# A change to a kernel

A Trainium2 kernel in Tile for eight cores. Each change is traced through the code before it is run; then its result is given, and at the end why.

## The inputs

From the reference program:

~~~python
kernel_name = 'mk_macaron_d1_jaxref_r4_bab598'
_drawn_inputs = setup_float32
def setup_float32(seed: int=0):
    np.random.seed(seed)
    _w = jnp.asarray
    def _L0_attn_setup():
        import jax, jax.numpy as jnp
        import numpy as np
        import math
        HIDDEN = 512
        NUM_HEADS = 16
        HEAD_SIZE = HIDDEN // NUM_HEADS
        BATCH = 2
        SEQ = 512
        key = jax.random.key(0)
        k_x, k_wq, k_bq, k_wo, k_bo = jax.random.split(key, 5)
        scale_in = 1.0 / math.sqrt(HIDDEN)
        return {'x': jax.random.normal(k_x, (BATCH, SEQ, HIDDEN), dtype=jnp.float32), 'Wqkv': jax.random.normal(k_wq, (HIDDEN, 3 * HIDDEN), dtype=jnp.float32) * scale_in, 'bqkv': jax.random.normal(k_bq, (3 * HIDDEN,), dtype=jnp.float32) * 0.01, 'Wo': jax.random.normal(k_wo, (HIDDEN, HIDDEN), dtype=jnp.float32) * scale_in, 'bo': jax.random.normal(k_bo, (HIDDEN,), dtype=jnp.float32) * 0.01}
    _L0_attn_in = _L0_attn_setup()
    def _L0_ffn_setup():
        import jax, jax.numpy as jnp
        import numpy as np
        B, S, D_IN, D_OUT = (4, 512, 512, 512)
        EPS = 1e-10
        key = jax.random.key(0)
        kx, kw, kb = jax.random.split(key, 3)
        x = jax.random.normal(kx, (B, S, D_IN), dtype=jnp.float32)
        weight = jax.random.normal(kw, (D_OUT, D_IN), dtype=jnp.float32) * 0.02
        bias = jax.random.normal(kb, (D_OUT,), dtype=jnp.float32) * 0.02
        return {'x': x, 'weight': weight, 'bias': bias}
    _L0_ffn_in = _L0_ffn_setup()
    _d = {'L0_attn_x': _L0_attn_in['x'], 'L0_attn_Wqkv': _L0_attn_in['Wqkv'], 'L0_attn_bqkv': _L0_attn_in['bqkv'], 'L0_attn_Wo': _L0_attn_in['Wo'], 'L0_attn_bo': _L0_attn_in['bo'], 'L0_ffn_weight': _L0_ffn_in['weight'], 'L0_ffn_bias': _L0_ffn_in['bias']}
    _x0 = _d['L0_attn_x']
    _d['L0_attn_x'] = jax.random.normal(jax.random.fold_in(jax.random.key(0), 1), (4, 1024, 512), dtype=_x0.dtype)
    del _x0
    return _d
def setup_float32(seed=0):
    import zlib
    import numpy as np
    out = dict(_drawn_inputs(seed))
    spreads = {}
    factors = {'L0_attn_bqkv': 5.845, 'L0_attn_bo': 5.996}
    for name, (base, spread) in spreads.items():
        noise = np.random.default_rng([zlib.crc32(name.encode()), seed]).standard_normal(out[name].shape)
        drawn = base * np.exp(spread * noise) if base else spread * noise
        out[name] = jnp.asarray(drawn.astype(out[name].dtype))
    for name, factor in factors.items():
        out[name] = (out[name] * factor).astype(out[name].dtype)
    return out
def setup_inputs():
    return {k: jnp.asarray(v).astype(jnp.bfloat16) for k, v in setup_float32(0).items()}
~~~

## The kernel

This version passes the check below. Lines that stand in the diff are not repeated here, as marked.

~~~python
import math
from concourse import bass, mybir
from concourse.libnrt import (
    PhysicalAddress,
    get_dma_mask_from_physical,
    logical_to_physical_core_id,
)
BF = mybir.dt.bfloat16
F32 = mybir.dt.float32
I32 = mybir.dt.int32
ACTF = mybir.ActivationFunctionType
ALU = mybir.AluOpType
AX = mybir.AxisListType
ENG = mybir.EngineType
D = 512
H = 16
HD = 32
VW = HD + 1
T = 4
LN_EPS = 1e-5
# ... lines 21 to 26 stand in the diff
    pa = PhysicalAddress.from_phys(phys)
    return pa, get_dma_mask_from_physical(arm.pa.phys, phys)
def kernel(tc, ins, outs):
    nc = tc.nc
    x_d = ins["L0_attn_x"]
    wqkv_d = ins["L0_attn_Wqkv"]
    bqkv_d = ins["L0_attn_bqkv"]
    wo_d = ins["L0_attn_Wo"]
    bo_d = ins["L0_attn_bo"]
    wf_d = ins["L0_ffn_weight"]
    bf_d = ins["L0_ffn_bias"]
    out_d = outs[0]
# ... lines 39 to 44 stand in the diff
        warm = cp.tile([128, 1], F32, name="warm")
        nc.vector.memset(warm[:], 0.0)
        ones_bf = cp.tile([128, D], BF, name="ones_bf")
        nc.vector.memset(ones_bf[:], 1.0)
        ones_f = cp.tile([128, 128], F32, name="ones_f")
        nc.vector.memset(ones_f[:], 1.0)
        wf = cp.tile([128, 4, D], BF, name="wf")
        for a in range(2):
            nc.scalar.dma_start(
                out=wf[:, 2 * a:2 * a + 2],
                in_=wf_d.rearrange("(a p) i -> p a i", p=128)[:, 2 * a:2 * a + 2],
            )
        nc.scalar.activation(warm[:], warm[:], ACTF.Exp)
        pid = nc.sync.partition_id()
        xs = cp.tile([128, T, D], BF, name="xs")
        xsrc = x_d.rearrange("(b) (t i g) d -> b g i t d", g=2, i=128)
        xmine = xsrc[bass.ds(pid // 2, 1), bass.ds(pid % 2, 1)].squeeze(0).squeeze(0)
        nc.sync.dma_start(out=xs[:, 0], in_=xmine[:, 0])
        nc.sync.dma_start(out=xs[:, 1:4], in_=xmine[:, 1:4])
        bfr = cp.tile([128, D], BF, name="bfr")
        nc.sync.dma_start(out=bfr[:], in_=bf_d[:].unsqueeze(0).broadcast_to([128, D]))
        wq = cp.tile([128, 4, 3 * D], BF, name="wq")
        wqv = wqkv_d.rearrange("(a p) n -> p a n", p=128)
        nc.sync.dma_start(out=wq[:, :, D:2 * D], in_=wqv[:, :, D:2 * D])
        bq12 = cp.tile([12, 128], BF, name="bq12")
        nc.sync.dma_start(out=bq12[:], in_=bqkv_d.rearrange("(f p) -> f p", p=128))
        for s in (2, 0):
            nc.sync.dma_start(out=wq[:, :, s * D:(s + 1) * D], in_=wqv[:, :, s * D:(s + 1) * D])
        bor = cp.tile([128, D], BF, name="bor")
        wo = cp.tile([128, 4, D], BF, name="wo")
        nc.sync.dma_start(out=wo[:], in_=wo_d.rearrange("(a p) n -> p a n", p=128))
        nc.sync.dma_start(out=bor[:], in_=bo_d[:].unsqueeze(0).broadcast_to([128, D]))
        ident = cp.tile([128, 128], BF, name="ident")
        nc.gpsimd.affine_select(
            out=ident[:], in_=ones_bf[:, 0:128], pattern=[[-1, 128]], compare_op=ALU.is_equal,
            fill=0.0, base=0, channel_multiplier=1,
        )
        masks = cp.tile([128, 2, 2, 64], BF, name="masks")
        for g in range(2):
            for lo, blk, own in ((0, 0, False), (64, 0, True), (0, 1, True), (64, 1, False)):
                nc.gpsimd.affine_select(
                    out=masks[lo:lo + 64, g, blk], in_=ones_bf[lo:lo + 64, 0:64],
                    pattern=[[1, 64]], compare_op=ALU.is_ge, fill=0.0,
                    base=0 if own else g - 1, channel_multiplier=-1,
                )
        ppid = nc.gpsimd.partition_id()
        mask = cp.tile([128, 1, 2, 64], BF, name="mask")
        nc.gpsimd.tensor_copy(out=mask[:], in_=masks[:, bass.ds(ppid % 2, 1)])
        kb = [cp.tile([128, 4, 4, 64], BF, name=f"kb{t}") for t in range(T)]
        vb = [cp.tile([128, 2, H, VW], BF, name=f"vb{t}") for t in range(T)]
        qz = [cp.tile([128, 4, 4, 128], BF, name=f"qz{t}") for t in range(T)]
        ga = [cp.tile([128, 8, D], BF, name=f"ga{t}") for t in range(T)]
        NPT = 4
        pts = [cp.tile([128, 2, 4, 128], BF, name=f"pt{i}") for i in range(NPT)]
        pds = [cp.tile([128, 64 + 1024], BF, name=f"pd{i}") for i in range(NPT)]
        def zero(ap):
            nc.gpsimd.memset(ap.bitcast(F32), 0.0)
        for t in range(T):
            nc.gpsimd.memset(vb[t][0:64, 0, :, HD:VW], 1.0)
            nc.gpsimd.memset(vb[t][64:128, 1, :, HD:VW], 1.0)
# ... lines 105 to 154 stand in the diff
                nc.tensor.matmul(dummy[:], lhsT=ones_bf[:, 0:128], rhs=ones_bf[:], start=True, stop=True)
        keep_warm(6)
        asum = cp.tile([128, 4], F32, name="asum")
        wr = cp.tile([128, 4, 4, 128], BF, name="wr")
        wtT = cp.tile([128, 4, D], BF, name="wtT")
        for a in range(4):
            tp = ps.tile([128, 4, 128], BF, name="tp", tag="mm")
            for i in range(4):
                nc.tensor.transpose(tp[:, i], wf[:, a, i * 128:(i + 1) * 128], ident[:])
            if a != 1:
                nc.vector.tensor_reduce(
                    out=asum[:, a:a + 1], in_=wf[:, a], axis=AX.X, op=ALU.add,
                    apply_absolute_value=True,
                )
            else:
# ... lines 170 to 179 stand in the diff
        inv_n = 1.0 / (D * D)
        nc.vector.tensor_scalar(thr[:, 0:1], scl[:], scalar1=0.5 * inv_n, scalar2=0.5 * W_EPS, op0=ALU.mult, op1=ALU.add)
        nc.vector.tensor_scalar(thr[:, 1:2], scl[:], scalar1=-0.5 * inv_n, scalar2=-0.5 * W_EPS, op0=ALU.mult, op1=ALU.add)
# ... lines 183 to 208 stand in the diff
            sems=3 * T,
        ) as cc:
            ksem, vsem, gsem = cc.sems[0:T], cc.sems[T:2 * T], cc.sems[2 * T:3 * T]
            def to_peer(sem, moves):
                inc = 0
                for arm in tc.SwitchCoreId([ENG.Pool]):
                    pa, mask_ = _target(arm, arm.logical % 8 ^ 1)
                    inc = mask_.bit_count() * len(moves)
                    for dst, src in moves:
                        cc.remote_dma(
                            dst, src, remote_sem=sem, pid=pa.pnc, routing_id=pa.rid,
                            dma_engine_mask=mask_,
# ... lines 221 to 382 stand in the diff
                        pa, m = _target(arm, 0)
                        cc.remote_dma(
# ... lines 385 to 391 stand in the diff
                for arm in tc.SwitchCoreId([ENG.SP]):
                    if arm.logical % 8 == 0:
                        nc.sync.dma_start(out=dst[:, 0, 0], in_=ob[:])
                        nc.sync.dma_start(out=dst[:, 0, 1], in_=ga[c][:, 1])
# ... lines 396 to 451 stand in the diff
~~~

## The check

Each version is built for the chip and then run in the instruction-level simulator with its race detector on. The run must end, and the outputs must be finite and agree with the reference within bounds. A version can fail by a data race, a semaphore race, a deadlock, NaN or inf, wrong values, a read of memory that it has not written, or a refusal by the build. The simulator fills memory that was never written with NaN and refuses most reads of bytes that still belong to an earlier tile. Tile gives a tile its slot at its first write; tiles of one tag take their slots in the order in which the code first writes them, while other ready work may be reordered; a deadlock over slots is found when the kernel is built.

## Change 1, to the kernel above

~~~diff
--- before.py
+++ after.py
@@ -21,6 +21,62 @@
 W_EPS = 1e-10
 def input_shard_spec():
     return {}
+class _Order:
+    def __init__(self, **slots):
+        self.free = {}
+        self.tasks = []
+        self.events = {}
+        self.slots = {k: [0.0] * n for k, n in slots.items()}
+    def add(self, prio, gen):
+        self.tasks.append([prio, len(self.tasks), gen, None, False])
+    def set(self, name, t):
+        self.events[name] = t
+    def release(self, name, t):
+        self.slots[name].append(t)
+    def _ask(self, task, value):
+        try:
+            task[3] = task[2].send(value)
+        except StopIteration:
+            task[4] = True
+    def run(self):
+        while True:
+            best = None
+            for task in list(self.tasks):
+                if task[4]:
+                    continue
+                if task[3] is None:
+                    self._ask(task, None)
+                while not task[4]:
+                    what = task[3][0]
+                    if what == "wait" and task[3][1] in self.events:
+                        self._ask(task, self.events[task[3][1]])
+                    else:
+                        break
+                if task[4] or task[3][0] == "wait":
+                    continue
+                if task[3][0] == "slot":
+                    have = self.slots[task[3][1]]
+                    if not have:
+                        continue
+                    key = (max(min(have), task[3][2]), task[0], task[1])
+                else:
+                    eng, cost, ready = task[3]
+                    key = (max(ready, self.free.get(eng, 0.0)), task[0], task[1])
+                if best is None or key < best[0]:
+                    best = key, task
+            if best is None:
+                break
+            key, task = best
+            if task[3][0] == "slot":
+                have = self.slots[task[3][1]]
+                have.remove(min(have))
+                self._ask(task, key[0])
+            else:
+                eng, cost, _ = task[3]
+                end = key[0] + cost
+                self.free[eng] = end
+                self._ask(task, end)
+        assert all(t[4] for t in self.tasks), [(t[0], t[3]) for t in self.tasks if not t[4]]
 def _target(arm, rank):
     base = arm.logical - arm.logical % 8
     phys = logical_to_physical_core_id(base + rank, arm.node_id_4, trn_type="TRN2")
@@ -39,6 +95,7 @@
     with (
         tc.sbuf_pool(name="const", bufs=1) as cp,
         tc.sbuf_pool(name="work", bufs=2) as wp,
+        tc.sbuf_pool(name="stat", bufs=4) as sp,
         tc.psum_pool(name="ps", bufs=2) as ps,
         tc.manual_schedule(engines={ENG.PE, ENG.Activation, ENG.DVE, ENG.Pool}),
     ):
@@ -105,50 +162,70 @@
         zero(qz[0][:].rearrange("p f r q -> p (f r q)"))
         for i in range(NPT):
             zero(pds[i][:, 0:512])
+        order = _Order(mm=2, sc=2, pv=1, pt=NPT, pd=NPT)
+        PE, ACT, DVE, POOL = "pe", "act", "dve", "pool"
+        HOP = 150
         act_copy, dve_copy = nc.scalar.copy, nc.vector.tensor_copy
-        def rsqrt(eng, var, tag):
-            v = wp.tile([128, 1], F32, name="rv" + tag)
-            w = wp.tile([128, 1], F32, name="rw" + tag)
-            y = [wp.tile([128, 1], F32, name=f"ry{i}" + tag) for i in range(3)]
-            u = [wp.tile([128, 1], F32, name=f"ru{i}" + tag) for i in range(2)]
+        def rsqrt(which, t, var, tag):
+            eng = nc.vector if which == DVE else nc.gpsimd
+            cost = [70, 70, 70, 190, 130, 190, 130] if which == DVE else [150] * 7
+            v = sp.tile([128, 1], F32, name="rv" + tag)
+            w = sp.tile([128, 1], F32, name="rw" + tag)
+            y = [sp.tile([128, 1], F32, name=f"ry{i}" + tag) for i in range(3)]
+            u = [sp.tile([128, 1], F32, name=f"ru{i}" + tag) for i in range(2)]
+            t = yield which, cost[0], t
             eng.tensor_scalar(v[:], var, scalar1=LN_EPS, scalar2=None, op0=ALU.add)
+            yield which, cost[1], t
             eng.tensor_scalar(w[:], var, scalar1=LN_EPS, scalar2=-0.5, op0=ALU.add, op1=ALU.mult)
-            yield
+            t = yield which, cost[2], t + 125
             eng.tensor_scalar(
                 y[0][:].bitcast(I32), v[:].bitcast(I32), scalar1=-0.5, scalar2=float(0x5F376908),
                 op0=ALU.mult, op1=ALU.add,
             )
-            yield
             for i, c in enumerate((1.5008789, 1.5000006)):
+                t = yield which, cost[3 + 2 * i], t + 125
                 eng.tensor_scalar(u[i][:], y[i][:], scalar1=y[i][:], scalar2=w[:], op0=ALU.mult, op1=ALU.mult)
-                yield
+                t = yield which, cost[4 + 2 * i], t + 125
                 eng.tensor_scalar(y[i + 1][:], u[i][:], scalar1=c, scalar2=y[i][:], op0=ALU.add, op1=ALU.mult)
-                yield
-            return y[2]
-        def normed(eng, src, tag):
-            st = wp.tile([128, 6], F32, name="st" + tag)
-            mv = wp.tile([128, 2], F32, name="mv" + tag)
+            return y[2], t
+        def normed(which, t, src, tag):
+            st = sp.tile([128, 6], F32, name="st" + tag)
+            mv = sp.tile([128, 2], F32, name="mv" + tag)
+            t = yield DVE, 602, t
             nc.vector.bn_stats(st[:], src)
-            yield
+            t = yield DVE, 75, t + 125
             nc.vector.bn_aggr(mv[:], st[:])
-            yield
-            rs = yield from rsqrt(eng, mv[:, 1:2], tag)
-            z = wp.tile([128, D], BF, name="z" + tag)
+            rs, t = yield from rsqrt(which, t + HOP, mv[:, 1:2], tag)
+            z = (sp if tag in "ab" else wp).tile([128, D], BF, name="z" + tag)
+            t = yield DVE, 400, t + HOP
             nc.vector.tensor_scalar(z[:], src, scalar1=mv[:, 0:1], scalar2=rs[:], op0=ALU.subtract, op1=ALU.mult)
-            yield
-            return z
-        def transposed(z, tag, copy):
+            return z, t
+        def transposed(t, z, tag, split=False):
+            s = yield "slot", "mm", t + HOP
+            t = yield PE, 260, s
             tp = ps.tile([128, 4, 128], BF, name="tpz" + tag, tag="mm")
             for i in range(4):
                 nc.tensor.transpose(tp[:, i], z[:, i * 128:(i + 1) * 128], ident[:])
-            zt = wp.tile([128, 4, 128], BF, name="zt" + tag)
-            copy(zt[:], tp[:])
-            return zt
-        def ffn(zt):
-            y = ps.tile([128, D], F32, name="y", tag="mm")
+            zt = (sp if tag in "ab" else wp).tile([128, 4, 128], BF, name="zt" + tag)
+            if split:
+                t1 = yield ACT, 265, t + HOP
+                act_copy(zt[:, 0:2], tp[:, 0:2])
+                t2 = yield DVE, 320, t + HOP
+                dve_copy(zt[:, 2:4], tp[:, 2:4])
+                t = max(t1, t2)
+            else:
+                t = yield ACT, 478, t + HOP
+                act_copy(zt[:], tp[:])
+            order.release("mm", t + HOP)
+            return zt, t
+        def product(t, lhsT, rhs, shape, name):
+            s = yield "slot", "mm", t + HOP
+            t = yield PE, 980, s
+            y = ps.tile(shape, F32, name=name, tag="mm")
+            flat = y[:] if len(shape) == 2 else y[:].rearrange("p h d -> p (h d)")
             for i in range(4):
-                nc.tensor.matmul(y[:], lhsT=zt[:, i], rhs=wtT[:, i], start=i == 0, stop=i == 3)
-            return y
+                nc.tensor.matmul(flat, lhsT=lhsT[:, i], rhs=rhs[:, i], start=i == 0, stop=i == 3)
+            return y, t
         dummy = ps.tile([128, D], F32, name="dummy", tag="sc")
         def keep_warm(n):
             for _ in range(n):
@@ -170,10 +247,11 @@
                 junk = wp.tile([128, D], BF, name="junk")
                 nc.scalar.activation(junk[:], wf[:, a], ACTF.Abs, accum_out=asum[:, a:a + 1])
             nc.scalar.copy(wr[:, :, a, :], tp[:])
-            keep_warm(2)
+            keep_warm(1)
+        keep_warm(2)
         tot_ps = ps.tile([128, 4], F32, name="mm")
         nc.tensor.matmul(tot_ps[:], lhsT=ones_f[:], rhs=asum[:], start=True, stop=True)
-        keep_warm(14)
+        keep_warm(16)
         scl = cp.tile([128, 1], F32, name="scl")
         nc.vector.tensor_reduce(out=scl[:], in_=tot_ps[:], axis=AX.X, op=ALU.add)
         thr = cp.tile([128, 3], F32, name="thr")
@@ -183,26 +261,35 @@
         nc.vector.tensor_scalar(thr[:, 2:3], scl[:], scalar1=0.5 * inv_n, scalar2=None, op0=ALU.mult)
         half = thr[:, 2:3]
         def ternary():
+            t = 0
             for i in range(4):
                 up = wp.tile([128, D], BF, name="up")
                 dn = wp.tile([128, D], BF, name="dn")
                 src = wr[:, i].rearrange("p a b -> p (a b)")
+                yield DVE, 263, t
                 nc.vector.tensor_scalar(up[:], src, scalar1=thr[:, 0:1], scalar2=None, op0=ALU.is_gt)
-                yield
+                t = yield DVE, 263, t
                 nc.vector.tensor_scalar(dn[:], src, scalar1=thr[:, 1:2], scalar2=None, op0=ALU.is_lt)
-                yield
+                t = yield DVE, 335, t + 125
                 nc.vector.tensor_tensor(wtT[:, i], up[:], dn[:], op=ALU.subtract)
-                yield
+                t -= 335
+            order.set("wt", t + 335 + HOP)
         hbf = cp.tile([128, D], F32, name="hbf")
         nc.gpsimd.tensor_scalar(hbf[:], bfr[:], scalar1=0.5, scalar2=None, op0=ALU.mult)
         xb = [cp.tile([128, D], F32, name=f"xb{t}") for t in range(T)]
-        for t in range(2):
-            nc.gpsimd.tensor_tensor(xb[t][:], xs[:, t], hbf[:], op=ALU.add)
         x1 = [cp.tile([128, D], F32, name=f"x1{t}") for t in range(T)]
         x1b = [cp.tile([128, D], F32, name=f"x1b{t}") for t in range(T)]
         bo2 = cp.tile([128, D], F32, name="bo2")
         bvb = cp.tile([128, 4, 128], BF, name="bvb")
         bq = cp.tile([128, 12], F32, name="bq")
+        def pool_early():
+            for t in range(T):
+                f = yield POOL, 1107, 0
+                nc.gpsimd.tensor_tensor(xb[t][:], xs[:, t], hbf[:], op=ALU.add)
+                order.set(f"xb{t}", f + HOP)
+            for t in range(1, T):
+                yield POOL, 1150, 0
+                zero(qz[t][:].rearrange("p f r q -> p (f r q)"))
         with tc.collective(
             replica_groups=[list(range(8))],
             shared_outs=[*(k[:] for k in kb), *(v[:] for v in vb), *(g[:] for g in ga)],
@@ -221,162 +308,219 @@
                         )
                 return inc
             def qkv_bias():
+                s = yield "slot", "mm", 3000
+                t = yield PE, 60, s
                 bp = ps.tile([128, 12], BF, name="bqp", tag="mm")
                 nc.tensor.transpose(bp[:], bq12[:], ident[0:12, 0:12])
+                t = yield DVE, 80, t + HOP
                 nc.vector.tensor_copy(bq[:], bp[:])
-            def out_bias():
+                order.release("mm", t + HOP)
+                order.set("bq", t)
+                t = yield POOL, 550, 9000
                 nc.gpsimd.tensor_copy(out=bvb[:], in_=bq[:, 8:12].unsqueeze(2).broadcast_to([128, 4, 128]))
-                bp = ps.tile([128, D], F32, name="bp", tag="mm")
-                for i in range(4):
-                    nc.tensor.matmul(bp[:], lhsT=bvb[:, i], rhs=wo[:, i], start=i == 0, stop=i == 3)
+                bp, t = yield from product(t, bvb, wo, [128, D], "bp")
+                t = yield DVE, 602, t + HOP
                 nc.vector.tensor_tensor(bo2[:], bp[:], bor[:], op=ALU.add)
-            def head(t):
-                early = t < 2
-                eng = nc.vector if early else nc.gpsimd
-                z = yield from normed(eng, xs[:, t], "a")
-                zt = transposed(z, "a", act_copy)
-                yield
-                y = ffn(zt)
-                nc.vector.scalar_tensor_tensor(x1[t][:], y[:], half, xb[t][:], op0=ALU.mult, op1=ALU.add)
-                yield
-                z = yield from normed(eng, x1[t][:], "b")
-                yield
-                zt = transposed(z, "b", act_copy)
-                yield
+                order.release("mm", t + HOP)
+                order.set("bo", t + HOP)
+            def head(i):
+                early = i < 2
+                z, t = yield from normed(DVE if early else POOL, 0, xs[:, i], "a")
+                zt, t = yield from transposed(t, z, "a")
+                w = yield "wait", "wt"
+                b = yield "wait", f"xb{i}"
+                y, t = yield from product(max(t, w), zt, wtT, [128, D], "y")
+                t = yield DVE, 663, max(b, t + HOP)
+                nc.vector.scalar_tensor_tensor(x1[i][:], y[:], half, xb[i][:], op0=ALU.mult, op1=ALU.add)
+                order.release("mm", t + HOP)
+                order.set(f"x1{i}", t + HOP)
+                z, t = yield from normed(DVE if early else POOL, t + 125, x1[i][:], "b")
+                zt, tz = yield from transposed(t, z, "b")
+                t = yield "slot", "mm", tz + HOP
                 kp = ps.tile([128, 4, 2, 64], F32, name="kp", tag="mm")
                 for f in range(4):
-                    for i in range(4):
+                    t = yield PE, 260, t
+                    for j in range(4):
                         nc.tensor.matmul(
                             kp[:, f].rearrange("p u c -> p (u c)"),
-                            lhsT=wq[:, i, D + f * 128:D + (f + 1) * 128], rhs=zt[:, i],
-                            start=i == 0, stop=i == 3,
+                            lhsT=wq[:, j, D + f * 128:D + (f + 1) * 128], rhs=zt[:, j],
+                            start=j == 0, stop=j == 3,
                         )
-                    yield
-                act_copy(kb[t][:, :, 0:4:3], kp[:])
-                kinc = to_peer(ksem[t], [(kb[t][:, f, p], kb[t][:, f, q]) for f in range(4) for p, q in ((1, 0), (2, 3))])
-                yield
-                vp = ps.tile([128, H, HD], F32, name="vp", tag="mm")
-                for i in range(4):
-                    nc.tensor.matmul(
-                        vp[:].rearrange("p h d -> p (h d)"), lhsT=zt[:, i], rhs=wq[:, i, 2 * D:3 * D],
-                        start=i == 0, stop=i == 3,
-                    )
-                yield
-                act_copy(vb[t][0:64, 0, :, 0:HD], vp[0:64])
-                dve_copy(vb[t][64:128, 1, :, 0:HD], vp[64:128])
-                vinc = to_peer(
-                    vsem[t],
-                    [(vb[t][64:128, 0], vb[t][0:64, 0]), (vb[t][0:64, 1], vb[t][64:128, 1])],
-                )
-                yield
-                if t == 0:
-                    qkv_bias()
+                t = yield ACT, 478, t + HOP
+                act_copy(kb[i][:, :, 0:4:3], kp[:])
+                order.release("mm", t + HOP)
+                order.add(0, exchange_k(i, t + HOP))
+                t = yield "slot", "mm", tz + HOP
                 qp = ps.tile([128, 4, 128], F32, name="qp", tag="mm")
                 for f in range(4):
-                    for i in range(4):
+                    t = yield PE, 260, t
+                    for j in range(4):
                         nc.tensor.matmul(
-                            qp[:, f], lhsT=wq[:, i, f * 128:(f + 1) * 128], rhs=zt[:, i],
-                            start=i == 0, stop=i == 3,
+                            qp[:, f], lhsT=wq[:, j, f * 128:(f + 1) * 128], rhs=zt[:, j],
+                            start=j == 0, stop=j == 3,
                         )
-                    yield
+                order.add(0, queries(i, qp, t + HOP))
+                vp, t = yield from product(tz, zt, wq[:, :, 2 * D:3 * D], [128, H, HD], "vp")
+                t1 = yield ACT, 478, t + HOP
+                act_copy(vb[i][0:64, 0, :, 0:HD], vp[0:64])
+                t2 = yield DVE, 598, t + HOP
+                dve_copy(vb[i][64:128, 1, :, 0:HD], vp[64:128])
+                t = max(t1, t2)
+                order.release("mm", t + HOP)
+                order.add(0, exchange_v(i, t + HOP))
+                yield "wait", "bo"
+                yield POOL, 1217, t
+                nc.gpsimd.tensor_tensor(x1b[i][:], x1[i][:], bo2[:], op=ALU.add)
+                order.set(f"x1b{i}", t + HOP)
+            def queries(i, qp, t):
+                b = yield "wait", "bq"
                 qb = wp.tile([128, 4, 128], BF, name="qb")
+                t = yield DVE, 602, max(t, b)
                 nc.vector.tensor_tensor(
                     qb[:], qp[:], bq[:, 0:4].unsqueeze(2).broadcast_to([128, 4, 128]), op=ALU.add,
                 )
-                yield
+                order.release("mm", t + HOP)
+                t += HOP
                 for r in range(4):
-                    eng.tensor_copy(out=qz[t][32 * r:32 * r + 32, :, r], in_=qb[32 * r:32 * r + 32])
-                    yield
-                cc.wait_inc(ksem[t], kinc, acquire=[kb[t][:, :, 1:3]])
-                cc.wait_inc(vsem[t], vinc, acquire=[vb[t][64:128, 0], vb[t][0:64, 1]])
-                if t == 0:
-                    out_bias()
-                if t + 2 < T:
-                    nc.gpsimd.tensor_tensor(xb[t + 2][:], xs[:, t + 2], hbf[:], op=ALU.add)
-                nc.gpsimd.tensor_tensor(x1b[t][:], x1[t][:], bo2[:], op=ALU.add)
-                if t + 1 < T:
-                    zero(qz[t + 1][:].rearrange("p f r q -> p (f r q)"))
-            pvs = {}
+                    if i < 2:
+                        f = yield DVE, 202, t
+                        nc.vector.tensor_copy(out=qz[i][32 * r:32 * r + 32, :, r], in_=qb[32 * r:32 * r + 32])
+                    else:
+                        f = yield POOL, 550, t
+                        nc.gpsimd.tensor_copy(out=qz[i][32 * r:32 * r + 32, :, r], in_=qb[32 * r:32 * r + 32])
+                order.set(f"q{i}", f + HOP)
+            def exchange_k(i, t):
+                t = yield POOL, 900, t
+                inc = to_peer(ksem[i], [(kb[i][:, f, p], kb[i][:, f, q]) for f in range(4) for p, q in ((1, 0), (2, 3))])
+                t = yield POOL, 100, t + 1800
+                cc.wait_inc(ksem[i], inc, acquire=[kb[i][:, :, 1:3]])
+                order.set(f"k{i}", t + HOP)
+            def exchange_v(i, t):
+                t = yield POOL, 700, t
+                inc = to_peer(
+                    vsem[i],
+                    [(vb[i][64:128, 0], vb[i][0:64, 0]), (vb[i][0:64, 1], vb[i][64:128, 1])],
+                )
+                t = yield POOL, 100, t + 1800
+                cc.wait_inc(vsem[i], inc, acquire=[vb[i][64:128, 0], vb[i][0:64, 1]])
+                order.set(f"v{i}", t + HOP)
+            steps = [(c, tt, f) for c in range(T) for tt in range(c + 1) for f in range(4)]
+            parts = [None] * len(steps)
             count = [0, 0]
-            def scores(step):
-                c, tt, f = step
-                dg = tt == c
-                sc = ps.tile([128, 2, 4, 128], F32, name="sc")
-                k = count[dg]
-                count[dg] += 1
-                lhs = [kb[tt][:, f, 2 * u:2 * u + 2, :].rearrange("p a b -> p (a b)") for u in range(2)]
-                if dg:
-                    half_sc = sc[:, 0, 0:2].rearrange("p a (b q) -> p (a b) q", b=2)
-                    nc.tensor.matmul(half_sc, lhsT=lhs[1], rhs=qz[c][:, f, :, 64:128], start=True, stop=True)
-                    nc.tensor.matmul(sc[:, 1], lhsT=lhs[0], rhs=qz[c][:, f], start=True, stop=True)
-                    pt = pds[k % NPT]
-                    v = pt[:, 64:1088].rearrange("p (b r q) -> p b r q", b=2, r=4)
-                    nc.scalar.activation(v[:, 0, :, 0:64], half_sc, ACTF.Exp, scale=1.0 / math.sqrt(HD))
-                    nc.scalar.activation(v[:, 1], sc[:, 1], ACTF.Exp, scale=1.0 / math.sqrt(HD))
-                else:
-                    for u in range(2):
-                        nc.tensor.matmul(sc[:, u], lhsT=lhs[u], rhs=qz[c][:, f], start=True, stop=True)
-                    pt = pts[k % NPT]
-                    nc.scalar.activation(pt[:], sc[:], ACTF.Exp, scale=1.0 / math.sqrt(HD))
-                return pt
-            def causal(step, pt):
-                if step[0] == step[1]:
-                    v = pt[:, 64:1088].rearrange("p (b r q) -> p b r q", b=2, r=4)[:, :, :, 0:64]
-                    nc.vector.tensor_tensor(
-                        v, v, mask[:, 0].unsqueeze(2).broadcast_to([128, 2, 4, 64]), op=ALU.mult,
-                    )
-            def values(step, pt, first):
-                c, tt, f = step
-                if first:
-                    pvs[c] = [ps.tile([128, 8, VW], F32, name=f"pv{b}", bufs=1) for b in range(2)], [True, True]
-                pv, fresh = pvs[c]
-                bank = f // 2
-                for r in range(4):
-                    h = 4 * f + r
-                    for u in range(2):
-                        if tt == c:
-                            o = 576 + 128 * r if u == 0 else 128 * r
-                            lhs = pt[:, o:o + 128]
-                        else:
-                            lhs = pt[:, u, r]
-                        nc.tensor.matmul(
-                            pv[bank][:, h % 8, :], lhsT=lhs, rhs=vb[tt][:, u, h, :],
-                            start=fresh[bank], stop=tt == c and u == 1, skip_group_check=True,
+            def scores():
+                for k, (c, tt, f) in enumerate(steps):
+                    t = yield "wait", f"q{c}"
+                    t = max(t, (yield "wait", f"k{tt}"))
+                    dg = tt == c
+                    t = yield "slot", "sc", t
+                    t = yield PE, 400 if dg else 500, t
+                    sc = ps.tile([128, 2, 4, 128], F32, name="sc")
+                    lhs = [kb[tt][:, f, 2 * u:2 * u + 2, :].rearrange("p a b -> p (a b)") for u in range(2)]
+                    if dg:
+                        half_sc = sc[:, 0, 0:2].rearrange("p a (b q) -> p (a b) q", b=2)
+                        nc.tensor.matmul(half_sc, lhsT=lhs[1], rhs=qz[c][:, f, :, 64:128], start=True, stop=True)
+                        nc.tensor.matmul(sc[:, 1], lhsT=lhs[0], rhs=qz[c][:, f], start=True, stop=True)
+                    else:
+                        for u in range(2):
+                            nc.tensor.matmul(sc[:, u], lhsT=lhs[u], rhs=qz[c][:, f], start=True, stop=True)
+                    parts[k] = sc
+                    order.set(f"sc{k}", t + HOP)
+            def exps():
+                for k, (c, tt, f) in enumerate(steps):
+                    t = yield "wait", f"sc{k}"
+                    sc = parts[k]
+                    dg = tt == c
+                    t = yield "slot", "pd" if dg else "pt", t
+                    n = count[dg]
+                    count[dg] += 1
+                    t = yield ACT, 742 if dg else 904, t
+                    if dg:
+                        half_sc = sc[:, 0, 0:2].rearrange("p a (b q) -> p (a b) q", b=2)
+                        pt = pds[n % NPT]
+                        v = pt[:, 64:1088].rearrange("p (b r q) -> p b r q", b=2, r=4)
+                        nc.scalar.activation(v[:, 0, :, 0:64], half_sc, ACTF.Exp, scale=1.0 / math.sqrt(HD))
+                        nc.scalar.activation(v[:, 1], sc[:, 1], ACTF.Exp, scale=1.0 / math.sqrt(HD))
+                    else:
+                        pt = pts[n % NPT]
+                        nc.scalar.activation(pt[:], sc[:], ACTF.Exp, scale=1.0 / math.sqrt(HD))
+                    parts[k] = pt
+                    order.release("sc", t + HOP)
+                    order.set(f"exp{k}", t + HOP)
+            def masks_on():
+                for k, (c, tt, f) in enumerate(steps):
+                    t = yield "wait", f"exp{k}"
+                    if tt == c:
+                        t = yield DVE, 340, t
+                        v = parts[k][:, 64:1088].rearrange("p (b r q) -> p b r q", b=2, r=4)[:, :, :, 0:64]
+                        nc.vector.tensor_tensor(
+                            v, v, mask[:, 0].unsqueeze(2).broadcast_to([128, 2, 4, 64]), op=ALU.mult,
                         )
-                        fresh[bank] = False
-            def tail(c):
+                        t += HOP
+                    order.set(f"p{k}", t)
+            def values():
+                for k, (c, tt, f) in enumerate(steps):
+                    t = yield "wait", f"p{k}"
+                    t = max(t, (yield "wait", f"v{tt}"))
+                    if tt == 0 and f == 0:
+                        t = max(t, (yield "slot", "pv", t))
+                        pv, fresh = [ps.tile([128, 8, VW], F32, name=f"pv{b}", bufs=1) for b in range(2)], [True, True]
+                    t = yield PE, 225, t
+                    pt, bank = parts[k], f // 2
+                    for r in range(4):
+                        h = 4 * f + r
+                        for u in range(2):
+                            if tt == c:
+                                o = 576 + 128 * r if u == 0 else 128 * r
+                                lhs = pt[:, o:o + 128]
+                            else:
+                                lhs = pt[:, u, r]
+                            nc.tensor.matmul(
+                                pv[bank][:, h % 8, :], lhsT=lhs, rhs=vb[tt][:, u, h, :],
+                                start=fresh[bank], stop=tt == c and u == 1, skip_group_check=True,
+                            )
+                            fresh[bank] = False
+                    order.release("pd" if tt == c else "pt", t + HOP)
+                    if tt == c and f == 3:
+                        order.add(6 + c, tail(c, pv, t + HOP))
+            def tail(c, pv, t):
                 last = c == T - 1
-                eng = nc.vector if last else nc.gpsimd
-                pv = pvs[c][0]
                 rd = wp.tile([128, 2, 8], F32, name="rd")
                 at = wp.tile([128, H, HD], BF, name="at")
+                t = yield DVE, 230, t
                 for b in range(2):
                     nc.vector.reciprocal(rd[:, b], pv[b][:, :, HD])
+                t = yield DVE, 670, t + 100
                 for b in range(2):
                     nc.vector.tensor_tensor(
                         at[:, 8 * b:8 * b + 8], pv[b][:, :, 0:HD],
                         rd[:, b].unsqueeze(2).broadcast_to([128, 8, HD]), op=ALU.mult,
                     )
-                yield
-                yield
-                att = transposed(at[:].rearrange("p h d -> p (h d)"), "o", act_copy)
-                yield
-                op = ps.tile([128, D], F32, name="op", tag="mm")
-                for i in range(4):
-                    nc.tensor.matmul(op[:], lhsT=att[:, i], rhs=wo[:, i], start=i == 0, stop=i == 3)
+                order.release("pv", t + HOP)
+                att, t = yield from transposed(t, at[:].rearrange("p h d -> p (h d)"), "o", last)
+                b = yield "wait", f"x1b{c}"
+                op, t = yield from product(t, att, wo, [128, D], "op")
                 x2 = wp.tile([128, D], F32, name="x2")
+                t = yield DVE, 602, max(b, t + HOP)
                 nc.vector.tensor_tensor(x2[:], op[:], x1b[c][:], op=ALU.add)
-                yield
-                z = yield from normed(eng, x2[:], "c")
-                x2b = wp.tile([128, D], F32, name="x2b")
-                nc.gpsimd.tensor_tensor(x2b[:], x2[:], hbf[:], op=ALU.add)
-                yield
-                zt = transposed(z, "c", act_copy)
-                yield
-                y = ffn(zt)
-                yield
+                order.release("mm", t + HOP)
+                order.add(7, bias2(c, x2, t + HOP))
+                z, t = yield from normed(DVE if last else POOL, t + 125, x2[:], "c")
+                zt, t = yield from transposed(t, z, "c", last)
+                x2b = yield "wait", f"x2b{c}"
+                y, t = yield from product(t, zt, wtT, [128, D], "y")
                 ob = cp.tile([128, D], BF, name=f"ob{c}")
-                nc.vector.scalar_tensor_tensor(ob[:], y[:], half, x2b[:], op0=ALU.mult, op1=ALU.add)
+                t = yield DVE, 663, t + HOP
+                nc.vector.scalar_tensor_tensor(ob[:], y[:], half, x2bs[c][:], op0=ALU.mult, op1=ALU.add)
+                order.release("mm", t + HOP)
+                order.add(0, gather(c, ob, t + HOP))
+            x2bs = {}
+            def bias2(c, x2, t):
+                t = yield POOL, 1217, t
+                x2bs[c] = wp.tile([128, D], F32, name="x2b")
+                nc.gpsimd.tensor_tensor(x2bs[c][:], x2[:], hbf[:], op=ALU.add)
+                order.set(f"x2b{c}", t + HOP)
+            def gather(c, ob, t):
+                t = yield POOL, 500, t
                 for arm in tc.SwitchCoreId([ENG.Pool]):
                     me = arm.logical % 8
                     if me:
@@ -385,7 +529,9 @@
                             ga[c][:, me], ob[:], remote_sem=gsem[c], pid=pa.pnc, routing_id=pa.rid,
                             dma_engine_mask=m,
                         )
-                    else:
+                yield POOL, 300, t + 3000
+                for arm in tc.SwitchCoreId([ENG.Pool]):
+                    if arm.logical % 8 == 0:
                         total = sum(_target(arm, r)[1].bit_count() for r in range(1, 8))
                         cc.wait_inc(gsem[c], total, acquire=[ga[c][:]])
                 dst = out_d.rearrange("b (t i g) d -> t i b g d", g=2, i=128)[c]
@@ -396,56 +542,13 @@
                         nc.sync.dma_start(
                             out=dst[:, 1:4], in_=ga[c][:, 2:8].rearrange("p (b g) d -> p b g d", g=2),
                         )
-            def advance(g, n):
-                for _ in range(n):
-                    if next(g, g) is g:
-                        return True
-                return False
-            steps = [(c, tt, f) for c in range(T) for tt in range(c + 1) for f in range(4)]
-            heads = [head(t) for t in range(T)]
-            tern = ternary()
-            n0 = 0
-            while not advance(heads[0], 1):
-                n0 += 1
-                advance(tern, 2 if n0 > 1 else 0)
-                if n0 == 9:
-                    for _ in tern:
-                        pass
-                if n0 > 12:
-                    advance(heads[1], 1)
-            LAG = 2
-            side, pts_of = [heads[1]], {}
-            rate = {}
-            def emit_values(k):
-                step = steps[k]
-                c = step[0]
-                values(step, pts_of.pop(k), k == 0 or steps[k - 1][0] != c)
-                if k == len(steps) - 1 or steps[k + 1][0] != c:
-                    side.append(tail(c))
-                    advance(side[-1], 1)
-            for k, step in enumerate(steps):
-                c = step[0]
-                if k == 0 or steps[k - 1][0] != c:
-                    if c:
-                        while not advance(heads[c], 1):
-                            pass
-                    if c == 0:
-                        side.append(heads[2])
-                    if c == 2:
-                        side.append(heads[3])
-                pts_of[k] = scores(step)
-                if k >= LAG:
-                    causal(steps[k - LAG], pts_of[k - LAG])
-                for g in list(side):
-                    if advance(g, 8 if g is heads[1] else 3 if g in heads else 2):
-                        side.remove(g)
-                if k >= LAG:
-                    emit_values(k - LAG)
-            for k in range(len(steps) - LAG, len(steps)):
-                causal(steps[k], pts_of[k])
-            for k in range(len(steps) - LAG, len(steps)):
-                emit_values(k)
-            while side:
-                for g in list(side):
-                    if advance(g, 1):
-                        side.remove(g)
+            order.add(1, ternary())
+            order.add(0, scores())
+            order.add(0, exps())
+            order.add(0, masks_on())
+            order.add(1, values())
+            for t in range(T):
+                order.add(2 + t, head(t))
+            order.add(8, qkv_bias())
+            order.add(9, pool_early())
+            order.run()
~~~

### Trace

1. The diff in order.
- `_Order`: a Python-only list scheduler; it touches no memory.
- New pool `sp` (`bufs=4`).
- `rsqrt` and `normed` stay generators; `transposed` and `product` become generators. Tags "a" and "b" move to `sp`, and all statistics move too. `transposed` gains `split`.
- `keep_warm` counts change, writing `dummy` only.
- `ternary` sets "wt". `pool_early` emits `xb` and the zeroing of `qz[1..3]`.
- `qkv_bias` also makes `bo2`. `head` is split into `queries`, `exchange_k` and `exchange_v`.
- `scores`, `exps`, `masks_on`, `values`, `tail`, `bias2` and `gather` become tasks. The old driver is replaced by `order.run()`.

2. `_Order.run`. Each task yields `(engine, cost, ready)`, and the code after the yield emits the instruction when `_ask` resumes it. The costs only choose an order. Four engines are under `manual_schedule`, so that order is their program order. Every producer must be emitted before its consumer, and for the slots it is enough that every slot's last reader is emitted before the slot's next first writer. The loop stops when nothing can go, and `assert all(t[4] ...)` turns a stuck task into a build failure. Event names are x1i, x1bi, xbi, x2bi, qi, ki, vi, sck, expk, pk, wt, bq and bo; none collide.

3. PSUM space and the mm slots. The banks are 2 for `mm`, 2×2 for `sc` (4096 B a tile) and 1+1 for `pv0`/`pv1`, which makes 8, the whole of PSUM. Each `mm` tile of the tasks takes a model slot: `tp` in `transposed`, the `product` tiles, `kp`, `qp` and `bqp`. Each `release` follows the emission of the last reader: `kp` after `act_copy(kb...)`, `vp` after both copies, `qp` in `queries` after the `qb` add, and `y`, `op`, `bp` after their DVE op. A third `mm` writer is therefore never emitted ahead of the reader it needs. Out-of-order release is harmless, since a slot comes from a free pool.

4. Can two `qp` tiles hold both slots while `queries` waits for "bq", which itself needs an `mm` slot at priority 8? By hand on DVE: ternary takes 0..526, head 0's `bn_stats` 526..1128, subtract to 1463, up/dn to 1989, head 0's aggregate to 2064, head 1's stats to 2666, subtract to 3001, and "wt" lands near 5158. Head 0's `z` comes near 6600, so no head asks for a slot before about 6700. `yield "slot", "mm", 3000` is thus granted first. The later `bq` copy only needs an idle DVE moment, as `queries` sits idle behind it. The second slot use in `qkv_bias` comes after "bq" is set, so `qp` tiles drain. No cycle.

5. Is the zeroing of `qz[1..3]` emitted before the copies into `qz`? No event ties `zero(qz[t]...)` in `pool_early` to `queries`, and a late zero would erase queries. Pool keys are 0, 1107, 2214 and 3321 for `xb`, then 4428, 5578 and 6728 for the zeros. Heads 2 and 3 insert 150-unit operations there, but each next one is ready 125 later, and in that gap `pool_early` (ready 0) has the earlier key. The last zero falls by about 8500. The first `queries` copy follows a head's first transpose (about 7700), `y` (about 8900), the second norm (about 12000), the transpose, and `qp`: about 15000. Head 1 is later still. These times are fixed numbers in Python, so the order is fixed at build, and Tile adds the dependency. The margin is wide.

6. Tiles outside the slot model. In `sp`, tags "a", "b" and "c" have four slots and exactly four users each (T = 4), so none is reused. In `wp` with two slots: `up`/`dn` of trip i+2 follow subtract i in one generator. `qb` of head 2 comes well after head 0's four DVE copies, which are ready at once at priority 0. For `rd`, `at`, `zto`, `x2`, `zc`, `ztc` and `x2b`, the third user is tail 2. It starts after the 8 steps of c=1 and 12 of c=2, about 18 µs of ACT work after tail 0 starts. Tail 0 needs about 10 µs plus its wait on `x1b0`, hence "bo". "bo" is a priority 8 job that can lag while heads fill `mm`, but heads 2 and 3 must deliver q and k before c=2 and c=3, so `mm` quiets before tail 2. This is an estimate rather than a closed bound.

7. SBUF space. `cp` sums to about 154.2 KB (the largest are `ga` 32768, `qz` 16384, `wq` 12288). `wp` is about 25 KB. `sp` is 16384 for the four `z`/`zt` tags plus 108 small tiles, about 3.5 KB at 32 B. The total is about 199,000 B against about 212,800 B, and it fits.

8. Attention chain. Step k=0: `scores` takes an sc slot after q0 and k0; `exps` replaces `parts[0]` with `pds[0]` and releases sc after the activations; `masks_on` multiplies; `values` waits p0 and v0. A middle step, k=4 (c=1, tt=0, f=0): "pt" is taken, `pts[0]`, and "pv" is asked for; it is released in `tail(0)` only after the `reciprocal` and both multiplies are emitted. At k=39, `f == 3` adds `tail(3)`. `pts[n % NPT]` reuses n-4 only after that step's release, as exps and values both run in order. `fresh` restarts with each new `pv` pair, so the first matmul per bank clears its bits.

9. `split` for the last tail: ACT reads `tp[:, 0:2]` and DVE reads `tp[:, 2:4]`. The tile is 1024 B, one bank, all quadrants, and the Trainium skill says two engines reading one bank and quadrant collide. Tile's bank-overlap tracking, however, serializes same-bank pairs of two engines within a tensor. `vp` is split at partition 64 into different quadrants, and is tracked as well.

10. Semaphores. `ksem[i]`, `vsem[i]` and `gsem[c]` each have one send set and one wait. Sends precede their waits in the Pool order, which is identical on all cores, so a wait depends only on earlier positions of peers. Remote writes go to `kb` parts 1,2 and the opposite `vb` halves, where nothing local writes; readers follow "k"/"v", set after `wait_inc` with `acquire`. The `vb` ones are set before the send. In `gather` the wait of core 0 moved into a second `SwitchCoreId`; the SP read comes after `acquire=[ga[c][:]]`. Core 0's Pool may stall there, but no other core waits on core 0 without an earlier send.

11. Remaining operands. `x2bs[c]` is read after waiting "x2b{c}"; `wtT` after "wt"; `x1b` after its event, and that add waits "bo". `wq[:, :, 2*D:3*D]` indexed by `[:, i]` is the same slice as before. Pool touches only SBUF. No DVE operation gains two PSUM inputs.

12. Weighing. No certain fault was found. The residual risk lies in the two-slot `wp` tags, where a bad order would end in a slot deadlock, and in the ungated zeroing. The riskiest new access is the `qz` copy in `queries` against `zero(qz[t]...)`; `yield POOL, 1150, 0` with ready time 0 closes it, several microseconds early. The forecast is a pass.

Verdict before the run: it passes the check (chance of passing: 83 in 100).

### Result

The version passed the check.

## Why change 1 passed

A near version deadlocked:

~~~text
concourse.bass_interp.DeadlockException: Deadlock detected!
 Core 0 deadlocked waiting for Sem109 (collective_8_88), sem=80 is_ge 88 in instruction I-63638
 Core 0 deadlocked waiting for Sem96 (barrier_Pool_Activation_PE_DVE_SP_gather), sem=3 is_ge 4 in instruction I-44603
~~~

From that version to this one:

~~~diff
--- before.py
+++ after.py
@@ -522,8 +522,6 @@
             def gather(c, ob, t):
                 t = yield POOL, 500, t
-                total = 0
                 for arm in tc.SwitchCoreId([ENG.Pool]):
                     me = arm.logical % 8
-                    total = sum(_target(arm, r)[1].bit_count() for r in range(1, 8))
                     if me:
                         pa, m = _target(arm, 0)
@@ -535,4 +533,5 @@
                 for arm in tc.SwitchCoreId([ENG.Pool]):
                     if arm.logical % 8 == 0:
+                        total = sum(_target(arm, r)[1].bit_count() for r in range(1, 8))
                         cc.wait_inc(gsem[c], total, acquire=[ga[c][:]])
                 dst = out_d.rearrange("b (t i g) d -> t i b g d", g=2, i=128)[c]
~~~

The most fragile place is the count that core 0 declares in `gather`. Seven cores each push `ob` to core 0, and each push adds as many increments as its own mask has bits. The total must therefore be formed from the paths between core 0 and ranks 1 to 7. The line that keeps it right is `total = sum(_target(arm, r)[1].bit_count() for r in range(1, 8))`, placed inside `if arm.logical % 8 == 0:`, so that `arm` is core 0's own arm. `_target` passes `arm.pa.phys` to the mask function, so the sum depends on the arm.

In the near version the same sum stood in the first `SwitchCoreId` loop, before `if me:`, and every arm overwrote `total`. The second loop then gave core 0 whatever the last arm had left. The message shows this: `collective_8_88` reached `sem=80` while the wait asked for 88. The message does not say which semaphore this is, but the lines that differ change only the count declared on `gsem[c]`, and with them mended the kernel passes. The barrier at 3 of 4 is likely the consequence.

The rule comes from the code and the message: a Python variable assigned in every arm keeps only the last arm's value. The simulator pass settles nothing about the chip.

The trace in hindsight. The outcome was right, but the deciding count was not examined: step 10 checks the order of sends and waits and never recounts `total`, nor `inc` in `to_peer`, also left by the last arm. The run settles that both match here.

Step 10, "Core 0's Pool may stall there": `wait_inc` by default executes nothing and holds no engine.
Step 4, "`z` comes near 6600": by its own tally `z` runs 6855 to 7255, and the slot request is at 7405. Its conclusion stands.
Step 5, "Heads 2 and 3 insert 150-unit operations there": the last zero runs 6728 to 7878, while head 2's first Pool operation is ready at 7005. Its "about 15000" is early too: by the listed costs the first copy into `qz` cannot come before about 17,400, so the margin is wider still.
Step 6, "about 18 µs of ACT work": those 20 steps cost 16,784. Step 6 rested on estimates; the result settles its slot doubt.

To carry over. When a per-core count is computed inside switch arms and used in a second switch, check that it is formed in the arm that waits, since the mask depends on the arm and a shared variable keeps the last arm's value.
